# First version of a software-pipelined DLRM tower: gathers, pairwise bilinear interaction in split float32r, and the top MLP, with hand-placed semaphores on all five engines

A Trainium2 kernel in raw Bass, reviewed for correctness before it was run.

## The reference

~~~python
import numpy as np
import jax
import jax.numpy as jnp
def _softmax(x, axis=-1):
    return jax.nn.softmax(x, axis=axis)
def _gelu(x):
    return jax.nn.gelu(x, approximate=True)
def _silu(x):
    return jax.nn.silu(x)
def _sigmoid(x):
    return jax.nn.sigmoid(x)
def _layernorm(x, axis=-1, eps=1e-05):
    m = jnp.mean(x, axis=axis, keepdims=True)
    v = jnp.var(x, axis=axis, keepdims=True)
    return (x - m) / jnp.sqrt(v + eps)
def _scatter_add(tgt, idx, src, axis=0):
    return tgt.at[idx].add(src)
def _segment_sum(src, seg, n):
    return jax.ops.segment_sum(src, seg, n)
kernel_name = 'mk_dlrm_tower_d1_rec_r8_a50d77'
def setup_inputs(seed: int=0):
    np.random.seed(seed)
    _w = jnp.asarray
    def _rec_inputs():
        import jax
        import jax.numpy as jnp
        _tk = jax.random.key(seed)
        dense_ctx = jax.random.normal(jax.random.fold_in(_tk, 190), (2048, 16), jnp.float32)
        ids = jnp.stack([jax.random.randint(jax.random.fold_in(_tk, 200 + f), (2048,), 0, v, jnp.int32) for f, v in enumerate([125000, 12500, 1250, 12500, 1000, 125000, 12500, 1000, 1000, 1250, 1250, 125000, 1250, 12500, 1000, 1250, 1000, 12500, 1250, 12500, 1000, 12500, 12500, 1250, 1000, 1250, 1000, 1250, 1000, 1000, 1000, 1000])], axis=1)
        tbl_0 = 0.05 * jax.random.normal(jax.random.fold_in(_tk, 500 + 0), (125000, 64), jnp.float32)
        tbl_1 = 0.05 * jax.random.normal(jax.random.fold_in(_tk, 500 + 1), (12500, 64), jnp.float32)
        tbl_2 = 0.05 * jax.random.normal(jax.random.fold_in(_tk, 500 + 2), (1250, 64), jnp.float32)
        tbl_3 = 0.05 * jax.random.normal(jax.random.fold_in(_tk, 500 + 3), (12500, 64), jnp.float32)
        tbl_4 = 0.05 * jax.random.normal(jax.random.fold_in(_tk, 500 + 4), (1000, 64), jnp.float32)
        tbl_5 = 0.05 * jax.random.normal(jax.random.fold_in(_tk, 500 + 5), (125000, 64), jnp.float32)
        tbl_6 = 0.05 * jax.random.normal(jax.random.fold_in(_tk, 500 + 6), (12500, 64), jnp.float32)
        tbl_7 = 0.05 * jax.random.normal(jax.random.fold_in(_tk, 500 + 7), (1000, 64), jnp.float32)
        tbl_8 = 0.05 * jax.random.normal(jax.random.fold_in(_tk, 500 + 8), (1000, 64), jnp.float32)
        tbl_9 = 0.05 * jax.random.normal(jax.random.fold_in(_tk, 500 + 9), (1250, 64), jnp.float32)
        tbl_10 = 0.05 * jax.random.normal(jax.random.fold_in(_tk, 500 + 10), (1250, 64), jnp.float32)
        tbl_11 = 0.05 * jax.random.normal(jax.random.fold_in(_tk, 500 + 11), (125000, 64), jnp.float32)
        tbl_12 = 0.05 * jax.random.normal(jax.random.fold_in(_tk, 500 + 12), (1250, 64), jnp.float32)
        tbl_13 = 0.05 * jax.random.normal(jax.random.fold_in(_tk, 500 + 13), (12500, 64), jnp.float32)
        tbl_14 = 0.05 * jax.random.normal(jax.random.fold_in(_tk, 500 + 14), (1000, 64), jnp.float32)
        tbl_15 = 0.05 * jax.random.normal(jax.random.fold_in(_tk, 500 + 15), (1250, 64), jnp.float32)
        tbl_16 = 0.05 * jax.random.normal(jax.random.fold_in(_tk, 500 + 16), (1000, 64), jnp.float32)
        tbl_17 = 0.05 * jax.random.normal(jax.random.fold_in(_tk, 500 + 17), (12500, 64), jnp.float32)
        tbl_18 = 0.05 * jax.random.normal(jax.random.fold_in(_tk, 500 + 18), (1250, 64), jnp.float32)
        tbl_19 = 0.05 * jax.random.normal(jax.random.fold_in(_tk, 500 + 19), (12500, 64), jnp.float32)
        tbl_20 = 0.05 * jax.random.normal(jax.random.fold_in(_tk, 500 + 20), (1000, 64), jnp.float32)
        tbl_21 = 0.05 * jax.random.normal(jax.random.fold_in(_tk, 500 + 21), (12500, 64), jnp.float32)
        tbl_22 = 0.05 * jax.random.normal(jax.random.fold_in(_tk, 500 + 22), (12500, 64), jnp.float32)
        tbl_23 = 0.05 * jax.random.normal(jax.random.fold_in(_tk, 500 + 23), (1250, 64), jnp.float32)
        tbl_24 = 0.05 * jax.random.normal(jax.random.fold_in(_tk, 500 + 24), (1000, 64), jnp.float32)
        tbl_25 = 0.05 * jax.random.normal(jax.random.fold_in(_tk, 500 + 25), (1250, 64), jnp.float32)
        tbl_26 = 0.05 * jax.random.normal(jax.random.fold_in(_tk, 500 + 26), (1000, 64), jnp.float32)
        tbl_27 = 0.05 * jax.random.normal(jax.random.fold_in(_tk, 500 + 27), (1250, 64), jnp.float32)
        tbl_28 = 0.05 * jax.random.normal(jax.random.fold_in(_tk, 500 + 28), (1000, 64), jnp.float32)
        tbl_29 = 0.05 * jax.random.normal(jax.random.fold_in(_tk, 500 + 29), (1000, 64), jnp.float32)
        tbl_30 = 0.05 * jax.random.normal(jax.random.fold_in(_tk, 500 + 30), (1000, 64), jnp.float32)
        tbl_31 = 0.05 * jax.random.normal(jax.random.fold_in(_tk, 500 + 31), (1000, 64), jnp.float32)
        _rk = jax.random.fold_in(_tk, 7)
        W_top1 = 0.0441942 * jax.random.normal(jax.random.fold_in(_tk, 801), (512, 512), jnp.float32)
        W_top2 = 0.0441942 * jax.random.normal(jax.random.fold_in(_tk, 802), (512, 256), jnp.float32)
        W_top3 = 0.0625 * jax.random.normal(jax.random.fold_in(_tk, 803), (256, 1), jnp.float32)
        b_top1 = jnp.zeros((512,), jnp.float32)
        b_top2 = jnp.zeros((256,), jnp.float32)
        return (dense_ctx, ids, tbl_0, tbl_1, tbl_2, tbl_3, tbl_4, tbl_5, tbl_6, tbl_7, tbl_8, tbl_9, tbl_10, tbl_11, tbl_12, tbl_13, tbl_14, tbl_15, tbl_16, tbl_17, tbl_18, tbl_19, tbl_20, tbl_21, tbl_22, tbl_23, tbl_24, tbl_25, tbl_26, tbl_27, tbl_28, tbl_29, tbl_30, tbl_31, W_top1, b_top1, W_top2, b_top2, W_top3)
    dense_ctx, ids, tbl_0, tbl_1, tbl_2, tbl_3, tbl_4, tbl_5, tbl_6, tbl_7, tbl_8, tbl_9, tbl_10, tbl_11, tbl_12, tbl_13, tbl_14, tbl_15, tbl_16, tbl_17, tbl_18, tbl_19, tbl_20, tbl_21, tbl_22, tbl_23, tbl_24, tbl_25, tbl_26, tbl_27, tbl_28, tbl_29, tbl_30, tbl_31, W_top1, b_top1, W_top2, b_top2, W_top3 = _rec_inputs()
    def _L0_rec_setup():
        import jax, jax.numpy as jnp
        import numpy as np
        key = jax.random.key(seed)
        k1, k2 = jax.random.split(key)
        B, F, D = (512, 32, 64)
        P = F * (F - 1) // 2
        x = jax.random.normal(k1, (B, F, D), dtype=jnp.float32)
        W = jax.random.normal(k2, (P, D, D), dtype=jnp.float32) * (1.0 / np.sqrt(D))
        return {'x': x, 'W': W}
    _L0_rec_all = _L0_rec_setup()
    _L0_rec_in = {k: v for k, v in _L0_rec_all.items() if k in ('W',)}
    del _L0_rec_all
    return {'dense_ctx': dense_ctx, 'ids': ids, 'tbl_0': tbl_0, 'tbl_1': tbl_1, 'tbl_2': tbl_2, 'tbl_3': tbl_3, 'tbl_4': tbl_4, 'tbl_5': tbl_5, 'tbl_6': tbl_6, 'tbl_7': tbl_7, 'tbl_8': tbl_8, 'tbl_9': tbl_9, 'tbl_10': tbl_10, 'tbl_11': tbl_11, 'tbl_12': tbl_12, 'tbl_13': tbl_13, 'tbl_14': tbl_14, 'tbl_15': tbl_15, 'tbl_16': tbl_16, 'tbl_17': tbl_17, 'tbl_18': tbl_18, 'tbl_19': tbl_19, 'tbl_20': tbl_20, 'tbl_21': tbl_21, 'tbl_22': tbl_22, 'tbl_23': tbl_23, 'tbl_24': tbl_24, 'tbl_25': tbl_25, 'tbl_26': tbl_26, 'tbl_27': tbl_27, 'tbl_28': tbl_28, 'tbl_29': tbl_29, 'tbl_30': tbl_30, 'tbl_31': tbl_31, 'W_top1': W_top1, 'b_top1': b_top1, 'W_top2': W_top2, 'b_top2': b_top2, 'W_top3': W_top3, 'L0_rec_W': _L0_rec_in['W']}
def reference(dense_ctx, ids, tbl_0, tbl_1, tbl_2, tbl_3, tbl_4, tbl_5, tbl_6, tbl_7, tbl_8, tbl_9, tbl_10, tbl_11, tbl_12, tbl_13, tbl_14, tbl_15, tbl_16, tbl_17, tbl_18, tbl_19, tbl_20, tbl_21, tbl_22, tbl_23, tbl_24, tbl_25, tbl_26, tbl_27, tbl_28, tbl_29, tbl_30, tbl_31, W_top1, b_top1, W_top2, b_top2, W_top3, L0_rec_W):
    import jax
    import jax.numpy as jnp
    def _L0_rec_ref(x, W):
        import jax, jax.numpy as jnp
        import numpy as np
        F = x.shape[1]
        idx_i, idx_j = np.triu_indices(F, k=1)
        xi = x[:, idx_i, :]
        xj = x[:, idx_j, :]
        left = jnp.einsum('bpd,pde->bpe', xi, W)
        out = jnp.sum(left * xj, axis=-1)
        return out
    e = jnp.stack([tbl_0[ids[:, 0]], tbl_1[ids[:, 1]], tbl_2[ids[:, 2]], tbl_3[ids[:, 3]], tbl_4[ids[:, 4]], tbl_5[ids[:, 5]], tbl_6[ids[:, 6]], tbl_7[ids[:, 7]], tbl_8[ids[:, 8]], tbl_9[ids[:, 9]], tbl_10[ids[:, 10]], tbl_11[ids[:, 11]], tbl_12[ids[:, 12]], tbl_13[ids[:, 13]], tbl_14[ids[:, 14]], tbl_15[ids[:, 15]], tbl_16[ids[:, 16]], tbl_17[ids[:, 17]], tbl_18[ids[:, 18]], tbl_19[ids[:, 19]], tbl_20[ids[:, 20]], tbl_21[ids[:, 21]], tbl_22[ids[:, 22]], tbl_23[ids[:, 23]], tbl_24[ids[:, 24]], tbl_25[ids[:, 25]], tbl_26[ids[:, 26]], tbl_27[ids[:, 27]], tbl_28[ids[:, 28]], tbl_29[ids[:, 29]], tbl_30[ids[:, 30]], tbl_31[ids[:, 31]]], axis=1)
    z = _L0_rec_ref(e, L0_rec_W)
    z = z.reshape(z.shape[0], -1)
    h = jnp.concatenate([z, dense_ctx], axis=1)
    h = jnp.maximum(h @ W_top1 + b_top1, 0.0)
    h = jnp.maximum(h @ W_top2 + b_top2, 0.0)
    y = h @ W_top3
    return y
_drawn_inputs = setup_inputs
def setup_inputs(seed=0):
    import zlib
    import numpy as np
    out = dict(_drawn_inputs(seed))
    spreads = {'b_top1': (0.0, 0.1), 'b_top2': (0.0, 0.1)}
    factors = {}
    for name, (base, spread) in spreads.items():
        noise = np.random.default_rng([zlib.crc32(name.encode()), seed]).standard_normal(out[name].shape)
        drawn = base * np.exp(spread * noise) if base else spread * noise
        out[name] = jnp.asarray(drawn.astype(out[name].dtype))
    for name, factor in factors.items():
        out[name] = (out[name] * factor).astype(out[name].dtype)
    return out
~~~

## The kernel

A first version; none has passed the check yet.

The kernel processes the batch in eight blocks of 256 rows. It gathers embedding pairs, transposes them, and forms all 496 bilinear interactions as 256 tiles, using weights and activations split into high and low float32r parts so that the fast matmul keeps near-fp32 accuracy. The first six feature pairs of the next block are turned during the tail of the current block, with the odd blocks' copies kept in `late`. Block 0 has its own start-up placement (`TURN_AT0`, `SPLIT_AT0`), and the MLP of one block runs inside the units of the next.

~~~python
from contextlib import ExitStack
import numpy as np
import concourse.bass as bass
from concourse import mybir
F32 = mybir.dt.float32
F32R = mybir.dt.float32r
U32 = mybir.dt.uint32
ALU = mybir.AluOpType
ACT = mybir.ActivationFunctionType
P = 128
BATCH = 2048
F = 32
D = 64
NB = 256
BLOCKS = BATCH // NB
BANK = 512
SUB = NB // P
PAIRS = F // 2
DENSE = 16
H1, H2 = 512, 256
TILES = [(i, k) for i in range(F - 2, -1, -1) for k in range((i + 1) // 2, PAIRS)]
UNIT = 4
UNITS = len(TILES) // UNIT
ROUNDS = 16
CHUNKS = UNITS // ROUNDS
LSLOTS, PSLOTS = 2, 4
SSLOTS = 4
RAWS = 4
EARLY = 6
WTILES = 8
WCHUNKS = len(TILES) // WTILES
WSTAGES = 3
MLPS = H1 // P + H2 // P + 1
FIRST = {i: min(q for q, t in enumerate(TILES) if t[0] == i) // UNIT for i in range(F - 1)}
LAST = {i: max(q for q, t in enumerate(TILES) if t[0] == i) // UNIT for i in range(F - 1)}
NEED = [n * n // UNIT for n in range(PAIRS)]
SPLIT_AT = [-7, -4, -2] + [max(n - 3, NEED[n] - 5) for n in range(3, PAIRS)]
LOW_AT = [p - 1 for p in SPLIT_AT]
HIGH_AT = [p - 2 for p in SPLIT_AT]
TURN_AT = [min(p - 5, -1) if n < EARLY else max(p - 5, 0) for n, p in enumerate(SPLIT_AT)]
HIGH_AT = [max(h, 0) if n >= EARLY else h for n, h in enumerate(HIGH_AT)]
TURN_AT0 = [max(0, u - 3) for u in NEED]
SPLIT_AT0 = [max(0, u - 2) for u in NEED]
L1_AT, L2_AT, L3_AT = 8, 13, 16
def at(places, places0, r, first, last):
    due = []
    if first:
        due += [(n, 0) for n in range(PAIRS) if places0[n] == r]
    else:
        due += [(n, 0) for n in range(PAIRS) if places[n] >= 0 and places[n] == r]
    if not last:
        due += [(n, 1) for n in range(PAIRS) if places[n] < 0 and places[n] + UNITS == r]
    return due
def dlrm_kernel(nc, ids, tables, w_pairs, dense_t, w_top1, w_dense, b_top1, w_top2, b_top2, w_top3,
                ident_in, sel_in, out):
    ctx = ExitStack()
    with ctx:
        def sb(name, cols, dt=F32):
            return ctx.enter_context(nc.sbuf_tensor(name, [P, cols], dt))
        def ps(name, cols):
            return ctx.enter_context(nc.psum_tensor(name, [P, cols], F32))
        def sem(name):
            return ctx.enter_context(nc.semaphore(name))
        w_split = sb("w_split", len(TILES) * P, F32R)
        late = sb("late", (EARLY + H1 // P + H2 // P) * NB)
        x_main = sb("x_main", PAIRS * NB)
        raw = sb("raw", RAWS * SUB * P)
        x_high = sb("x_high", NB, F32R)
        x_low = sb("x_low", 2 * NB)
        s_high = sb("s_high", SSLOTS * NB, F32R)
        s_low = sb("s_low", SSLOTS * NB, F32R)
        prods = sb("prods", PSLOTS * UNIT * NB)
        z = sb("z", CHUNKS * NB)
        dense = sb("dense", NB)
        w1 = sb("w1", CHUNKS * H1)
        w1d = sb("w1d", H1)
        w2 = sb("w2", (H1 // P) * H2)
        w3 = sb("w3", H2 // P)
        b1 = sb("b1", H1 // P)
        b2 = sb("b2", H2 // P)
        ident = sb("ident", P)
        sel = sb("sel", 62)
        idx = sb("idx", SUB * F, U32)
        h1 = late[:, EARLY * NB:(EARLY + H1 // P) * NB]
        h2 = late[:, (EARLY + H1 // P) * NB:]
        y = h2[0:1, 0:NB]
        wcols = WTILES * P
        left = ps("left", LSLOTS * UNIT * NB)
        z_sum = ps("z_sum", 2 * BANK)
        turned = ps("turned", BANK)
        mlp = ps("mlp", BANK)
        consts_in = sem("consts_in")
        top_in = sem("top_in")
        zeroed = sem("zeroed")
        ids_in = sem("ids_in")
        dense_in = sem("dense_in")
        gathered = [sem(f"gathered{s}") for s in range(RAWS)]
        w_in = [sem(f"w_in{s}") for s in range(WSTAGES)]
        w_rounded = sem("w_rounded")
        w_ready = sem("w_ready")
        x_turned = sem("x_turned")
        x_ready = sem("x_ready")
        high_ready = sem("high_ready")
        low_ready = sem("low_ready")
        s_ready = sem("s_ready")
        left_ready = sem("left_ready")
        prods_ready = sem("prods_ready")
        prods_summed = sem("prods_summed")
        z_ready = sem("z_ready")
        mlp_out = sem("mlp_out")
        mlp_taken = sem("mlp_taken")
        y_out = sem("y_out")
        def x_at(k, parity):
            if parity and k >= PAIRS - EARLY:
                return late, (k - (PAIRS - EARLY)) * NB
            return x_main, k * NB
        def x_pair(k, parity):
            tensor, c = x_at(k, parity)
            return tensor[:, c:c + NB]
        def before(sem_count, first, count):
            return not first or sem_count + count > 0
        block = ctx.enter_context(nc.Block())
        @block.sync
        def _(sp):
            sp.dma_start(ident[:, :], ident_in).then_inc(consts_in, 16)
            sp.dma_start(sel[:, :], sel_in).then_inc(consts_in, 16)
            for c in range(WCHUNKS):
                stage = late[:, (c % WSTAGES) * wcols:(c % WSTAGES + 1) * wcols]
                if c >= WSTAGES:
                    sp.wait_ge(w_ready, c - WSTAGES + 1)
                for half in (0, D):
                    sp.dma_start(stage[half:half + D, :], w_pairs[:, c * wcols:(c + 1) * wcols])\
                        .then_inc(w_in[c % WSTAGES], 16)
            sp.dma_start(w1[:, :].rearrange("p (c n) -> p c n", c=CHUNKS),
                         w_top1.rearrange("(c p) n -> p c n", p=P)).then_inc(top_in, 16)
            sp.dma_start(w2[:, :].rearrange("p (c n) -> p c n", c=H1 // P),
                         w_top2.rearrange("(c p) n -> p c n", p=P)).then_inc(top_in, 16)
            sp.dma_start(w3[:, :], w_top3).then_inc(top_in, 16)
            sp.dma_start(b1[:, :], b_top1).then_inc(top_in, 16)
            sp.dma_start(b2[:, :], b_top2).then_inc(top_in, 16)
            sp.wait_ge(zeroed, 2)
            sp.dma_start(w1d[0:DENSE, :], w_dense).then_inc(top_in, 16)
            sp.dma_start(dense[0:DENSE, :], dense_t[:, 0:NB]).then_inc(dense_in, 16)
            with sp.Fori(1, BLOCKS) as t:
                sp.wait_ge(mlp_out, t * MLPS - MLPS + H1 // P)
                sp.dma_start(dense[0:DENSE, :], dense_t[:, bass.ds(t * NB, NB)]).then_inc(dense_in, 16)
                sp.wait_ge(mlp_taken, t * MLPS)
                sp.dma_start(out[:, bass.ds(t * NB - NB, NB)], y).then_inc(y_out, 16)
            sp.wait_ge(mlp_taken, BLOCKS * MLPS)
            sp.dma_start(out[:, (BLOCKS - 1) * NB:], y).then_inc(y_out, 16)
            sp.wait_ge(y_out, 16 * BLOCKS)
        @block.gpsimd
        def _(pool):
            def gather_block(t, first):
                if not first:
                    for s in range(RAWS):
                        pool.wait_ge(gathered[s], t * (PAIRS // RAWS * 2 * SUB * 16))
                pool.dma_start(idx[:, :], ids[0] if first else ids[bass.ds(t, 1), :, :].rearrange(
                    "a p c -> (a p) c")).then_inc(ids_in, 16)
                pool.wait_ge(ids_in, 16 if first else t * 16 + 16)
                for n in range(PAIRS):
                    if not first or n >= RAWS:
                        pool.wait_ge(x_turned, n - RAWS + 1 if first else t * PAIRS + (n - RAWS + 1))
                    pool.wait_ge(ids_in, 16)
                    for h in range(2):
                        f = 2 * (PAIRS - 1 - n) + h
                        for s in range(SUB):
                            c = ((n % RAWS) * SUB + s) * P + h * D
                            pool.indirect_dma_start(
                                raw[:, c:c + D], None, tables[f],
                                bass.IndirectOffsetOnAxis(ap=idx[:, f * SUB + s:f * SUB + s + 1], axis=0),
                            ).then_inc(gathered[n % RAWS], 16)
            gather_block(0, True)
            with pool.Fori(1, BLOCKS) as t:
                gather_block(t, False)
        @block.tensor
        def _(pe):
            def turn(t, n, ahead):
                g = (t + ahead) * PAIRS + n
                pe.wait_ge(gathered[n % RAWS], (t + ahead) * (PAIRS // RAWS * 2 * SUB * 16)
                           + (n // RAWS + 1) * 2 * SUB * 16)
                if not isinstance(g, int) or g >= 1:
                    pe.wait_ge(x_ready, g)
                for s in range(SUB):
                    c = ((n % RAWS) * SUB + s) * P
                    last = nc.tensor.transpose(turned[:, s * P:(s + 1) * P],
                                               raw[:, c:c + P], ident[:, :])
                last.then_inc(x_turned, 1)
            def multiply(t, r, first):
                if first and r % (WTILES // UNIT) == 0:
                    pe.wait_ge(w_ready, r // (WTILES // UNIT) + 1)
                if not first or r >= LSLOTS:
                    pe.wait_ge(prods_ready, t * UNITS + (r - LSLOTS + 1))
                for a in range(UNIT):
                    q = r * UNIT + a
                    i = TILES[q][0]
                    if a == 0 or i != TILES[q - 1][0]:
                        pe.wait_ge(s_ready, t * (F - 1) + (F - 1 - i))
                    o = left[:, ((r % LSLOTS) * UNIT + a) * NB:((r % LSLOTS) * UNIT + a + 1) * NB]
                    w = w_split[:, q * P:(q + 1) * P]
                    c = (i % SSLOTS) * NB
                    nc.tensor.matmul(o, w, s_high[:, c:c + NB], start=True, stop=False)
                    last = nc.tensor.matmul(o, w, s_low[:, c:c + NB], start=False, stop=True)
                last.then_inc(left_ready, 1)
            def reduce(t, r, first):
                c, s = divmod(r, ROUNDS)
                if s == 0 and (not first or c >= 2):
                    pe.wait_ge(z_ready, t * CHUNKS + (c - 1))
                pe.wait_ge(prods_ready, t * UNITS + (r + 1))
                for g in range(UNIT):
                    last = nc.tensor.matmul(z_sum[32 * g:32 * g + 32, (c % 2) * BANK:(c % 2) * BANK + NB],
                                            sel[:, 30 - 2 * s:62 - 2 * s],
                                            prods[:, ((r % PSLOTS) * UNIT + g) * NB:((r % PSLOTS) * UNIT + g + 1) * NB],
                                            start=(s == 0), stop=(s == ROUNDS - 1))
                last.then_inc(prods_summed, 1)
            def layer1(t, j, once):
                if j == 0:
                    if once:
                        pe.wait_ge(top_in, 16 * 6)
                    pe.wait_ge(z_ready, t * CHUNKS + CHUNKS)
                    pe.wait_ge(dense_in, t * 16 + 16)
                if not once or j:
                    pe.wait_ge(mlp_taken, t * MLPS + j)
                for c in range(CHUNKS):
                    nc.tensor.matmul(mlp[:, 0:NB], w1[:, c * H1 + j * P:c * H1 + (j + 1) * P],
                                     z[:, c * NB:(c + 1) * NB], start=(c == 0), stop=False)
                nc.tensor.matmul(mlp[:, 0:NB], w1d[:, j * P:(j + 1) * P], dense[:, :], start=False, stop=True)\
                    .then_inc(mlp_out, 1)
            def layer2(t, j):
                pe.wait_ge(mlp_taken, t * MLPS + (H1 // P + j))
                for c in range(H1 // P):
                    last = nc.tensor.matmul(mlp[:, 0:NB], w2[:, c * H2 + j * P:c * H2 + (j + 1) * P],
                                            h1[:, c * NB:(c + 1) * NB], start=(c == 0), stop=(c == H1 // P - 1))
                last.then_inc(mlp_out, 1)
            def layer3(t):
                pe.wait_ge(mlp_taken, t * MLPS + H1 // P + H2 // P)
                for c in range(H2 // P):
                    last = nc.tensor.matmul(mlp[0:1, 0:NB], w3[:, c:c + 1], h2[:, c * NB:(c + 1) * NB],
                                            start=(c == 0), stop=(c == H2 // P - 1))
                last.then_inc(mlp_out, 1)
            def top(t, r, once):
                if L1_AT <= r < L1_AT + H1 // P:
                    layer1(t, r - L1_AT, once)
                if L2_AT <= r < L2_AT + H2 // P:
                    layer2(t, r - L2_AT)
                if r == L3_AT:
                    layer3(t)
            def run_block(t, first=False, last=False, once=False):
                for r in range(UNITS):
                    for n, ahead in at(TURN_AT, TURN_AT0, r, first, last):
                        turn(t, n, ahead)
                    multiply(t, r, first)
                    if r % 2:
                        for d in (3, 2):
                            if r >= d:
                                reduce(t, r - d, first)
                            elif not first:
                                reduce(t - 1, r - d + UNITS, once)
                    if not first:
                        top(t - 1, r, once)
            pe.wait_ge(consts_in, 32)
            run_block(0, first=True)
            run_block(1, once=True)
            with pe.Fori(2, BLOCKS - 1) as t:
                run_block(t)
            run_block(BLOCKS - 1, last=True)
            for r in (UNITS - 2, UNITS - 1):
                reduce(BLOCKS - 1, r, False)
            for r in range(UNITS):
                top(BLOCKS - 1, r, False)
        @block.scalar
        def _(act):
            def round_w(c):
                act.wait_ge(w_in[c % WSTAGES], (c // WSTAGES + 1) * 32)
                nc.scalar.copy(w_split[:, c * wcols:(c + 1) * wcols],
                               late[:, (c % WSTAGES) * wcols:(c % WSTAGES + 1) * wcols]).then_inc(w_rounded, 1)
            def take_x(t, n, ahead, parity, first):
                k = PAIRS - 1 - n
                g = (t + ahead) * PAIRS + n
                act.wait_ge(x_turned, g + 1)
                if ahead and first:
                    act.wait_ge(w_ready, WCHUNKS)
                elif not first:
                    act.wait_ge(prods_ready, (t - 1 + ahead) * UNITS if ahead else t * UNITS)
                nc.scalar.copy(x_pair(k, (parity + ahead) % 2), turned[:, 0:NB])\
                    .then_inc(x_ready, 1)
            def high(t, n, ahead, parity):
                g = (t + ahead) * PAIRS + n
                act.wait_ge(x_ready, g + 1)
                if not isinstance(g, int) or g >= 1:
                    act.wait_ge(low_ready, g)
                nc.scalar.copy(x_high[:, :], x_pair(PAIRS - 1 - n, (parity + ahead) % 2)).then_inc(high_ready, 1)
            def split(t, n, ahead, parity, first):
                k = PAIRS - 1 - n
                x = x_pair(k, (parity + ahead) % 2)
                for i in (2 * k + 1, 2 * k):
                    if i > F - 2:
                        continue
                    c = (i % SSLOTS) * NB
                    rows = slice(D, P) if i % 2 else slice(0, D)
                    if i + SSLOTS <= F - 2:
                        act.wait_ge(left_ready, (t + ahead) * UNITS + (LAST[i + SSLOTS] + 1))
                    elif not (first and not ahead):
                        act.wait_ge(left_ready, (t + ahead) * UNITS + (LAST[i % SSLOTS] + 1 - UNITS))
                    nc.scalar.copy(s_high[0:D, c:c + NB], x[rows, :])
                    nc.scalar.copy(s_high[D:P, c:c + NB], x[rows, :])
                    act.wait_ge(low_ready, (t + ahead) * PAIRS + (n + 1))
                    low = x_low[rows, (n % 2) * NB:(n % 2 + 1) * NB]
                    nc.scalar.copy(s_low[0:D, c:c + NB], low)
                    nc.scalar.copy(s_low[D:P, c:c + NB], low).then_inc(s_ready, 1)
            def take_z(t, c, once):
                act.wait_ge(prods_summed, t * UNITS + (c + 1) * ROUNDS)
                if not once:
                    act.wait_ge(mlp_out, (t - 1) * MLPS + H1 // P)
                nc.scalar.copy(z[:, c * NB:(c + 1) * NB], z_sum[:, (c % 2) * BANK:(c % 2) * BANK + NB])\
                    .then_inc(z_ready, 1)
            def relu(t, m, once):
                act.wait_ge(mlp_out, t * MLPS + (m + 1))
                if once and m == 0:
                    act.wait_ge(w_ready, WCHUNKS)
                if m < H1 // P:
                    nc.scalar.activation(h1[:, m * NB:(m + 1) * NB], mlp[:, 0:NB], ACT.Relu, bias=b1[:, m:m + 1])\
                        .then_inc(mlp_taken, 1)
                else:
                    j = m - H1 // P
                    if not once:
                        act.wait_ge(y_out, t * 16)
                    nc.scalar.activation(h2[:, j * NB:(j + 1) * NB], mlp[:, 0:NB], ACT.Relu, bias=b2[:, j:j + 1]).then_inc(mlp_taken, 1)
            def take_y(t, once):
                act.wait_ge(mlp_out, t * MLPS + MLPS)
                nc.scalar.copy(y, mlp[0:1, 0:NB]).then_inc(mlp_taken, 1)
            def top(t, r, once):
                if L1_AT + 1 <= r < L1_AT + 1 + H1 // P:
                    relu(t, r - L1_AT - 1, once)
                if L2_AT + 1 <= r < L2_AT + 1 + H2 // P:
                    relu(t, r - L2_AT - 1 + H1 // P, once)
                if r == L3_AT + 1:
                    take_y(t, once)
            def run_block(t, parity, first=False, last=False, once=False):
                for r in range(UNITS):
                    if first:
                        for c in range(WCHUNKS):
                            if W_AT[c] == r:
                                round_w(c)
                    for n, ahead in at(TURN_AT, TURN_AT0, r, first, last):
                        take_x(t, n, ahead, parity, first)
                    pairs = at(HIGH_AT, SPLIT_AT0, r, first, last)
                    splits = at(SPLIT_AT, SPLIT_AT0, r, first, last)
                    for n, ahead in pairs:
                        high(t, n, ahead, parity)
                        if (n, ahead) in splits:
                            split(t, n, ahead, parity, first)
                    for n, ahead in splits:
                        if (n, ahead) not in pairs:
                            split(t, n, ahead, parity, first)
                    if r == 2 and not first:
                        take_z(t - 1, CHUNKS - 1, once)
                    if r > 2 and r % ROUNDS == 2:
                        take_z(t, r // ROUNDS - 1, first)
                    if not first:
                        top(t - 1, r, once)
            run_block(0, 0, first=True)
            run_block(1, 1, once=True)
            with act.Fori(2, BLOCKS - 2, 2) as t:
                run_block(t, 0)
                run_block(t + 1, 1)
            run_block(BLOCKS - 2, 0)
            run_block(BLOCKS - 1, 1, last=True)
            take_z(BLOCKS - 1, CHUNKS - 1, False)
            for r in range(UNITS):
                top(BLOCKS - 1, r, False)
        @block.vector
        def _(dve):
            def split_w(c):
                dve.wait_ge(w_rounded, c + 1)
                cols = slice(c * wcols, (c + 1) * wcols)
                nc.vector.tensor_tensor(w_split[D:P, cols],
                                        late[D:P, (c % WSTAGES) * wcols:(c % WSTAGES + 1) * wcols],
                                        w_split[D:P, cols].bitcast(F32), ALU.subtract).then_inc(w_ready, 1)
            def low(t, n, ahead, parity, first):
                g = (t + ahead) * PAIRS + n
                dve.wait_ge(high_ready, g + 1)
                if n >= 2:
                    dve.wait_ge(s_ready, (t + ahead) * (F - 1) + 2 * (n - 2) + 1)
                elif not (first and not ahead):
                    dve.wait_ge(s_ready, (t + ahead) * (F - 1) + 2 * (n - 2))
                nc.vector.tensor_tensor(x_low[:, (n % 2) * NB:(n % 2 + 1) * NB],
                                        x_pair(PAIRS - 1 - n, (parity + ahead) % 2),
                                        x_high[:, :].bitcast(F32), ALU.subtract).then_inc(low_ready, 1)
            def products(t, r, parity, first):
                dve.wait_ge(left_ready, t * UNITS + (r + 1))
                if not first or r >= PSLOTS:
                    dve.wait_ge(prods_summed, t * UNITS + (r - PSLOTS + 1))
                a = 0
                while a < UNIT:
                    tensor, c = x_at(TILES[r * UNIT + a][1], parity)
                    b = a + 1
                    while b < UNIT:
                        tb, cb = x_at(TILES[r * UNIT + b][1], parity)
                        if tb is not tensor or cb != c + (b - a) * NB:
                            break
                        b += 1
                    o, l = (r % PSLOTS) * UNIT, (r % LSLOTS) * UNIT
                    last = nc.vector.tensor_tensor(prods[:, (o + a) * NB:(o + b) * NB],
                                                   left[:, (l + a) * NB:(l + b) * NB],
                                                   tensor[:, c:c + (b - a) * NB], ALU.mult)
                    a = b
                last.then_inc(prods_ready, 1)
            def run_block(t, parity, first=False, last=False):
                for r in range(UNITS):
                    if first:
                        for c in range(WCHUNKS):
                            if W_AT[c] == r:
                                split_w(c)
                    for n, ahead in at(LOW_AT, SPLIT_AT0, r, first, last):
                        low(t, n, ahead, parity, first)
                    products(t, r, parity, first)
            nc.vector.memset(w1d[:, :], 0.0).then_inc(zeroed, 1)
            nc.vector.memset(dense[:, :], 0.0).then_inc(zeroed, 1)
            run_block(0, 0, first=True)
            with dve.Fori(1, BLOCKS - 1, 2) as t:
                run_block(t, 1)
                run_block(t + 1, 0)
            run_block(BLOCKS - 1, 1, last=True)
W_AT = [max(0, int(1.4 * c) - 2) for c in range(WCHUNKS)]
def pair_number(i, j):
    return i * (F - 1) - i * (i - 1) // 2 + (j - i - 1)
def kernel(**inputs):
    import concourse.bacc as bacc
    from concourse.bass_utils import run_bass_kernel_spmd
    w = inputs["L0_rec_W"]
    w_pairs = np.zeros((D, len(TILES), 2, D), w.dtype)
    w_top1 = np.zeros((CHUNKS * P, H1), w.dtype)
    for q, (i, k) in enumerate(TILES):
        for h in range(2):
            if 2 * k + h > i:
                p = pair_number(i, 2 * k + h)
                w_pairs[:, q, h, :] = w[p]
                c, s, g = q // (UNIT * ROUNDS), q // UNIT % ROUNDS, q % UNIT
                w_top1[c * P + 32 * g + 2 * s + h] = inputs["W_top1"][p]
    sel = np.zeros((P, 62), w.dtype)
    sel[:D, 30] = 1
    sel[D:, 31] = 1
    ids = np.ascontiguousarray(inputs["ids"].reshape(BLOCKS, SUB, P, F).transpose(0, 2, 3, 1))
    arrays = {
        "ids": ids.reshape(BLOCKS, P, F * SUB),
        "w_pairs": w_pairs.reshape(D, len(TILES) * P),
        "dense_t": np.ascontiguousarray(inputs["dense_ctx"].T),
        "w_top1": w_top1,
        "w_dense": np.ascontiguousarray(inputs["W_top1"][F * (F - 1) // 2:]),
        "b_top1": np.ascontiguousarray(inputs["b_top1"].reshape(H1 // P, P).T),
        "w_top2": np.ascontiguousarray(inputs["W_top2"]),
        "b_top2": np.ascontiguousarray(inputs["b_top2"].reshape(H2 // P, P).T),
        "w_top3": np.ascontiguousarray(inputs["W_top3"].reshape(H2 // P, P).T),
        "ident": np.eye(P, dtype=w.dtype),
        "sel": sel,
    }
    for f in range(F):
        arrays[f"tbl_{f}"] = np.ascontiguousarray(inputs[f"tbl_{f}"])
    nc = bacc.Bacc("TRN2", target_bir_lowering=False, num_devices=1)
    ap = {}
    for name, a in arrays.items():
        dt = U32 if name == "ids" else mybir.dt.from_np(a.dtype)
        ap[name] = nc.dram_tensor(f"in_{name}", a.shape, dt, kind="ExternalInput").ap()
    out = nc.dram_tensor("out_y", (1, BATCH), F32, kind="ExternalOutput").ap()
    dlrm_kernel(nc, ap["ids"], [ap[f"tbl_{f}"] for f in range(F)], ap["w_pairs"], ap["dense_t"], ap["w_top1"],
                ap["w_dense"], ap["b_top1"], ap["w_top2"], ap["b_top2"], ap["w_top3"], ap["ident"], ap["sel"], out)
    arrays["ids"] = arrays["ids"].view(np.uint32)
    result = run_bass_kernel_spmd(nc, [{f"in_{k}": v for k, v in arrays.items()}], core_ids=[0])
    return result.results[0]["out_y"].reshape(BATCH, 1)
~~~

## The check

The check is the build for the chip, then a run in the instruction-level simulator with its race detector on. The run must end, and the outputs must be finite and agree with the reference within bounds. The ways it can end:

A. it passes
B. a data race: two accesses to the same memory (SBUF, PSUM or DRAM) that nothing orders, a PSUM bank conflict among them
C. a semaphore race: a wait that different increments can meet, or an increment or clear that is not ordered with a wait and can change what the wait sees
D. deadlock or hang: instructions wait on each other for ever, whether the build finds the cycle, the simulator stops, or the run times out
E. NaN or inf turns up in an output or on the way
F. wrong values: finite, but they differ from the reference by more than the check allows
G. a read of memory that was never written or still holds another tile's data, or an access out of bounds
H. the build refuses the kernel: no space, an operand or instruction that the hardware rules do not allow, or a check of the builder such as low-precision accumulation
I. the chip stops the program with an error

## The review, before the run

**Shapes and space.**
- `TILES` has 256 entries, so `UNITS` is 64 and `CHUNKS` is 4.
- SBUF adds up to 211,992 bytes per partition. The Trainium skill's SBUF page leaves 224 − 16, about 208 KiB, so it fits with under 1 KiB to spare.
- PSUM takes 4 + 2 + 1 + 1 banks, exactly eight.
- Weight slots for `2*k+h <= i` are zero. `w1d` and `dense` are cleared before their 16 rows arrive, ordered by `zeroed`. No unwritten read was found.

**PSUM.**
- Each `left` group finishes before the next `start=True` in its bank. The four `z_sum` groups sit in separate quadrants.
- Bank reuse is ordered: `left` by `prods_ready >= r-1`, `z_sum` by `z_ready >= c-1`, `turned` by `x_ready >= g`, and `mlp` by `mlp_taken`.

**Weight staging.** There are three stages and two DMAs per `w_in`, with a wait for 32 per use. Refill waits `w_ready >= c-2`, which follows both the ACT and the DVE read. `W_AT[c] <= 2c`, so no unit waits for a chunk scheduled after it.

**Gathers.** Four DMAs share `gathered[n % RAWS]`, and the waits are for the full 64. Slot reuse waits on `x_turned`. `idx` is reloaded only after all earlier gathers have landed.

**x_high, x_low and s slots.** `high` waits `low_ready >= g`. The slot waits through `LAST` are right. In `low`, the wait `2 * (n - 2)` for n < 2 in later blocks is two short: pair 14 ends at `t*31-2`, not `t*31-4`. ACT issues `high` for that pair after the earlier splits, so `high_ready` covers it.

**Start of block 0.** ACT's split of pair 2 waits `left_ready >= 1`. Unit 0 needs only `s_ready >= 3`, which pairs 0 and 1 supply. Units 0 to 51 proceed.

**Least trusted place: the seam from block 0's placement to the look-ahead.** `turn` requires strict order of g through `pe.wait_ge(x_ready, g)`, since `turned` is one bank. In steady state the turns of pairs 6 to 15 fall at 0, 2, 6, 10, 15, 20, 26, 32, 39, 46. The next block's pairs 0 to 5 follow at 52, 55, 57, 59, 60, 61, so g rises monotonically.

Block 0 draws its own pairs from `TURN_AT0 = [max(0, u - 3) for u in NEED]`. `NEED[15]` is 225 // 4 = 56, so pair 15 turns at r = 53. `at` also adds the look-ahead entries in block 0. `TURN_AT[0]` is min(-7 - 5, -1) = -12, so block 1's pair 0 turns at r = 52, one unit before block 0's pair 15.

At r = 52 PE runs `turn(0, 0, 1)` with g = 16.
- PE waits `x_ready >= 16`. Only pairs 0 to 14 have been turned and taken, so `x_ready` is 15.
- The sixteenth increment needs pair 15's transpose, which PE issues at r = 53, behind this wait.
- ACT at r = 52 is in `take_x(0, 0, 1)`, waiting `x_turned >= 17` while the count is 15.
- DVE waits `left_ready >= 53`, and `multiply(0, 52)` sits behind the blocked turn.
- The gather for g = 16 needs only `x_turned >= 13`, so Pool supplies data but cannot free PE.

No other code increments `x_ready` or `x_turned`, so nothing breaks the cycle. The later look-ahead placements in block 0 (high at 55, low at 56, split at 57) do follow `SPLIT_AT0[15]` = 54. Only the turn is inverted.

**Numerics.** The high and low parts of both operands are multiplied, and the reductions and MLP run in fp32. No concern was found.

**What could come first.** The tight SBUF total or a builder rule on float32r or column tiles could refuse the kernel. No unordered access was found before unit 52.

Chances: A 2%, B 3%, C 1%, D 87%, E 0.5%, F 1%, G 0.5%, H 4.5%, I 0.5%.

Forecast: D

## The result

The version deadlocked.

~~~text
DeadlockException: Deadlock detected!
simulate(): machine quiescent with 9 timeline(s) still parked — deadlock:
  core 0 I-1556: parked on DeviceAcquire { device: Engine { engine: PE, component: WAIT_STAGE }, role: OTHER, parts: DeviceParts { mask: 65535, mode: 0 } }
  core 0 I-1556: parked on SemWait { wait: SyncWait { sync_type: semaphore, id: 115, ant_name: Some("x_ready"), wait_mode: sem_ge_imm, wait_value: Some(16), wait_reg: None }, receive_overhead_ns: 29 }
  core 0 I-1557: parked on DeviceAcquire { device: Engine { engine: PE, component: WAIT_STAGE }, role: OTHER, parts: DeviceParts { mask: 65535, mode: 0 } }
  core 0 I-1560: parked on DeviceAcquire { device: Engine { engine: PE, component: WAIT_STAGE }, role: OTHER, parts: DeviceParts { mask: 65535, mode: 0 } }
  core 0 I-475: parked on SemWait { wait: SyncWait { sync_type: semaphore, id: 114, ant_name: Some("x_turned"), wait_mode: sem_ge_reg, wait_value: None, wait_reg: Some("Pool_tmp_421") }, receive_overhead_ns: 8 }
  core 0 I-5648: parked on SemWait { wait: SyncWait { sync_type: semaphore, id: 114, ant_name: Some("x_turned"), wait_mode: sem_ge_imm, wait_value: Some(17), wait_reg: None }, receive_overhead_ns: 4 }
  core 0 I-7768: parked on SemWait { wait: SyncWait { sync_type: semaphore, id: 119, ant_name: Some("left_ready"), wait_mode: sem_ge_imm, wait_value: Some(53), wait_reg: None }, receive_overhead_ns: 11 }
  core 0 I-9046: parked on SemWait { wait: SyncWait { sync_type: semaphore, id: 123, ant_name: Some("mlp_out"), wait_mode: sem_ge_reg, wait_value: None, wait_reg: Some("SP_tmp_162") }, receive_overhead_ns: 0 }
  Core 0: PE waits for ACT, ACT waits for PE.
  The program has branches, so an instruction said to be still to come may never run.
  Core 0: PE is stuck at I-1556 (Matmult, kernel.py:186): x_ready (Sem115) is 15 and must be >= 16. ACT I-5649 (TensorCopy, kernel.py:285) would add 1, but comes 1 instruction after I-5648, where ACT is stuck; 80 more instructions would add to it.
  Core 0: ACT is stuck at I-5648 (EventSemaphore, just before kernel.py:285): x_turned (Sem114) is 15 and must be >= 17. PE I-1557 (Matmult, kernel.py:186) would add 1, but comes 1 instruction after I-1556, where PE is stuck; 48 more instructions would add to it.
  Core 0: PL is stuck at I-475 (EventSemaphore, just before kernel.py:169): x_turned (Sem114) is 15 and must be >= 16. PE I-1557 (Matmult, kernel.py:186) would add 1, but comes 1 instruction after I-1556, where PE is stuck; 48 more instructions would add to it.
[cut]
~~~

## The repair

A later version passed the same check. Against the failing version:

~~~diff
--- before.py
+++ after.py
@@ -33,23 +33,25 @@
 MLPS = H1 // P + H2 // P + 1
 FIRST = {i: min(q for q, t in enumerate(TILES) if t[0] == i) // UNIT for i in range(F - 1)}
 LAST = {i: max(q for q, t in enumerate(TILES) if t[0] == i) // UNIT for i in range(F - 1)}
+SPLIT_AT = {}
+for i in range(F - 2, -1, -1):
+    had = LAST[i + SSLOTS] if i + SSLOTS <= F - 2 else LAST[i % SSLOTS] - UNITS
+    SPLIT_AT[i] = max(FIRST[i] - 5, had, SPLIT_AT.get(i + 1, -UNITS))
 NEED = [n * n // UNIT for n in range(PAIRS)]
-SPLIT_AT = [-7, -4, -2] + [max(n - 3, NEED[n] - 5) for n in range(3, PAIRS)]
-LOW_AT = [p - 1 for p in SPLIT_AT]
-HIGH_AT = [p - 2 for p in SPLIT_AT]
-TURN_AT = [min(p - 5, -1) if n < EARLY else max(p - 5, 0) for n, p in enumerate(SPLIT_AT)]
-HIGH_AT = [max(h, 0) if n >= EARLY else h for n, h in enumerate(HIGH_AT)]
-TURN_AT0 = [max(0, u - 3) for u in NEED]
-SPLIT_AT0 = [max(0, u - 2) for u in NEED]
+START = [SPLIT_AT[min(2 * (PAIRS - 1 - n) + 1, F - 2)] for n in range(PAIRS)]
+LOW_AT = [p - 1 for p in START]
+HIGH_AT = [p - 2 if n < EARLY else max(p - 2, 0) for n, p in enumerate(START)]
+TURN_AT = [-12, -9, -7, -5, -4, -3] + [max(p - 5, 0) for p in START[EARLY:]]
+TURN_AT0 = [min(max(0, u - 3), UNITS + TURN_AT[0] - 2) for u in NEED]
+HIGH_AT0 = [max(0, u - 2) for u in NEED]
+SPLIT_AT0 = {i: HIGH_AT0[PAIRS - 1 - i // 2] for i in range(F - 1)}
 L1_AT, L2_AT, L3_AT = 8, 13, 16
 def at(places, places0, r, first, last):
-    due = []
-    if first:
-        due += [(n, 0) for n in range(PAIRS) if places0[n] == r]
-    else:
-        due += [(n, 0) for n in range(PAIRS) if places[n] >= 0 and places[n] == r]
+    own = places0 if first else places
+    order = sorted(own, reverse=True) if isinstance(own, dict) else range(len(own))
+    due = [(n, 0) for n in order if own[n] == r and own[n] >= 0]
     if not last:
-        due += [(n, 1) for n in range(PAIRS) if places[n] < 0 and places[n] + UNITS == r]
+        due += [(n, 1) for n in order if places[n] < 0 and places[n] + UNITS == r]
     return due
 def dlrm_kernel(nc, ids, tables, w_pairs, dense_t, w_top1, w_dense, b_top1, w_top2, b_top2, w_top3,
                 ident_in, sel_in, out):
@@ -290,24 +292,21 @@
                 if not isinstance(g, int) or g >= 1:
                     act.wait_ge(low_ready, g)
                 nc.scalar.copy(x_high[:, :], x_pair(PAIRS - 1 - n, (parity + ahead) % 2)).then_inc(high_ready, 1)
-            def split(t, n, ahead, parity, first):
-                k = PAIRS - 1 - n
-                x = x_pair(k, (parity + ahead) % 2)
-                for i in (2 * k + 1, 2 * k):
-                    if i > F - 2:
-                        continue
-                    c = (i % SSLOTS) * NB
-                    rows = slice(D, P) if i % 2 else slice(0, D)
-                    if i + SSLOTS <= F - 2:
-                        act.wait_ge(left_ready, (t + ahead) * UNITS + (LAST[i + SSLOTS] + 1))
-                    elif not (first and not ahead):
-                        act.wait_ge(left_ready, (t + ahead) * UNITS + (LAST[i % SSLOTS] + 1 - UNITS))
-                    nc.scalar.copy(s_high[0:D, c:c + NB], x[rows, :])
-                    nc.scalar.copy(s_high[D:P, c:c + NB], x[rows, :])
-                    act.wait_ge(low_ready, (t + ahead) * PAIRS + (n + 1))
-                    low = x_low[rows, (n % 2) * NB:(n % 2 + 1) * NB]
-                    nc.scalar.copy(s_low[0:D, c:c + NB], low)
-                    nc.scalar.copy(s_low[D:P, c:c + NB], low).then_inc(s_ready, 1)
+            def split(t, i, ahead, parity, first):
+                n = PAIRS - 1 - i // 2
+                x = x_pair(i // 2, (parity + ahead) % 2)
+                c = (i % SSLOTS) * NB
+                rows = slice(D, P) if i % 2 else slice(0, D)
+                if i + SSLOTS <= F - 2:
+                    act.wait_ge(left_ready, (t + ahead) * UNITS + (LAST[i + SSLOTS] + 1))
+                elif not (first and not ahead):
+                    act.wait_ge(left_ready, (t + ahead) * UNITS + (LAST[i % SSLOTS] + 1 - UNITS))
+                nc.scalar.copy(s_high[0:D, c:c + NB], x[rows, :])
+                nc.scalar.copy(s_high[D:P, c:c + NB], x[rows, :])
+                act.wait_ge(low_ready, (t + ahead) * PAIRS + (n + 1))
+                low = x_low[rows, (n % 2) * NB:(n % 2 + 1) * NB]
+                nc.scalar.copy(s_low[0:D, c:c + NB], low)
+                nc.scalar.copy(s_low[D:P, c:c + NB], low).then_inc(s_ready, 1)
             def take_z(t, c, once):
                 act.wait_ge(prods_summed, t * UNITS + (c + 1) * ROUNDS)
                 if not once:
@@ -344,15 +343,16 @@
                                 round_w(c)
                     for n, ahead in at(TURN_AT, TURN_AT0, r, first, last):
                         take_x(t, n, ahead, parity, first)
-                    pairs = at(HIGH_AT, SPLIT_AT0, r, first, last)
+                    highs = at(HIGH_AT, HIGH_AT0, r, first, last)
                     splits = at(SPLIT_AT, SPLIT_AT0, r, first, last)
-                    for n, ahead in pairs:
+                    for i, ahead in splits:
+                        if (PAIRS - 1 - i // 2, ahead) not in highs:
+                            split(t, i, ahead, parity, first)
+                    for n, ahead in highs:
                         high(t, n, ahead, parity)
-                        if (n, ahead) in splits:
-                            split(t, n, ahead, parity, first)
-                    for n, ahead in splits:
-                        if (n, ahead) not in pairs:
-                            split(t, n, ahead, parity, first)
+                        for i, far in splits:
+                            if (PAIRS - 1 - i // 2, far) == (n, ahead):
+                                split(t, i, far, parity, first)
                     if r == 2 and not first:
                         take_z(t - 1, CHUNKS - 1, once)
                     if r > 2 and r % ROUNDS == 2:
@@ -412,7 +412,7 @@
                         for c in range(WCHUNKS):
                             if W_AT[c] == r:
                                 split_w(c)
-                    for n, ahead in at(LOW_AT, SPLIT_AT0, r, first, last):
+                    for n, ahead in at(LOW_AT, HIGH_AT0, r, first, last):
                         low(t, n, ahead, parity, first)
                     products(t, r, parity, first)
             nc.vector.memset(w1d[:, :], 0.0).then_inc(zeroed, 1)
~~~

## Which parts matter

Each of these was run through the same check:

- only the part of the repair at lines 36 to 52 (from `NEED = [n * n // UNIT for n in range(PAIRS)]`) of the failing version: was refused by the build ("IndexError: list index out of range /   line 273, in dlrm_kernel: @block.scalar /   line 364, in _: run_block(0, 0, first=True)")
- only the part of the repair at lines 293 to 310 (from `def split(t, n, ahead, parity, first):`) of the failing version: deadlocked, as before
- the repair without its part at lines 347 to 355 (from `pairs = at(HIGH_AT, SPLIT_AT0, r, first, last)`) of the failing version: was refused by the build ("IndexError: list index out of range /   line 273, in dlrm_kernel: @block.scalar /   line 361, in _: run_block(0, 0, first=True)")
- the repair without its part at lines 415 to 415 (from `for n, ahead in at(LOW_AT, SPLIT_AT0, r, first, last):`) of the failing version: was refused by the build ("IndexError: list index out of range /   line 372, in dlrm_kernel: @block.vector /   line 420, in _: run_block(0, 0, first=True)")

## Why

**The lines.** Each pair turn has a number, `g = (t + ahead) * PAIRS + n`. `turned` is a single PSUM bank, so the waits assume the turns are issued in rising g. PE waits `pe.wait_ge(x_ready, g)` and ACT waits `act.wait_ge(x_turned, g + 1)`. The order actually issued comes from two tables that were never compared:

- `TURN_AT0 = [max(0, u - 3) for u in NEED]` places block 0's own pairs. `NEED[14]` is 49 and `NEED[15]` is 56, so pair 14 turns at unit 46 and pair 15 at unit 53.
- `TURN_AT` places the look-ahead pairs. Entry 0 is min(-7 - 5, -1) = -12, and -12 + 64 = 52.

So in block 0, block 1's pair 0 (g = 16) is issued at unit 52, one unit before block 0's pair 15 (g = 15).

**How the message comes about.** After unit 46, fifteen pairs (g = 0 to 14) have been turned and copied, so `x_turned` and `x_ready` are both 15.

- PE's code order is: g = 16's two transposes at unit 52, then `multiply(0, 52)`, then g = 15's transposes at unit 53. It parks on the first transpose, I-1556, with `x_ready` at 15 and 16 needed.
- ACT's code order is the same: g = 16's copy at unit 52, then g = 15's copy at unit 53. It parks at I-5648, with `x_turned` at 15 and 17 needed.
- The next `x_ready` increment is ACT's copy I-5649, just behind that wait. The next `x_turned` increment is PE's second transpose I-1557, just behind PE's. Even I-1557 would only bring `x_turned` to 16. The count 17 also needs pair 15's transposes, which come later still on PE.

The rest follow from this. DVE waits `left_ready` 53, which is `multiply(0, 52)`, behind PE's turn. Pool waits `x_turned` 16, which is `t * PAIRS + (n - RAWS + 1)` at t = 1, n = 3. SP waits `mlp_out` for block 0's MLP, which PE runs only during block 1.

**What the repair does.** The line `TURN_AT0 = [min(max(0, u - 3), UNITS + TURN_AT[0] - 2) for u in NEED]` caps block 0's turns at 64 - 12 - 2 = 50. Pair 15 now turns at 50, after pair 14 at 46 and before g = 16 at 52. The six look-ahead entries keep their old values, -12 to -3. This cures the fault, because issue order matches g again and no wait was removed.

The other lines change placement in another way. `SPLIT_AT` and `SPLIT_AT0` become dictionaries by feature, `split` takes a feature, and a split is placed no earlier than the last use of its slot. By the code, none of that reorders the turns.

**What the part runs settle.** They do not isolate the capping line.

- Three were refused with an IndexError. In all three the code shows why: an old call such as `at(HIGH_AT, SPLIT_AT0, r, first, last)` takes feature keys up to 30 from the dictionary and indexes a 16-entry list. Those edits are needed because the tables changed type.
- The new `split` alone deadlocked. But the old callers hand it a pair number, so at unit 0 it would wait for `LAST[4] + 1` = 49 multiplies. That run may have stopped elsewhere, and its tool text is not printed.

A smaller change the code supports for this fault is to cap the old `TURN_AT0` alone at 50, leaving the rest as it was (not run). Whether another stall would follow is not shown.

## On a chip

It would hang on a chip as well: PE and ACT wait on semaphore counts that only instructions behind their own waits can supply, and nothing else increments them. This rests on the code, and on the Trainium skill's "Debugging Trainium Hangs", which lists unsatisfiable semaphore waits as a cause of kernel hangs. No chip run is shown.

## The review in hindsight

The forecast was right, and the tool's counts match the review's: `x_ready` 15 against 16, `x_turned` 15 against 17, `left_ready` 53. The deciding step was to evaluate both tables to numbers and compare them at the seam: `TURN_AT[0]` gives unit 52 and `TURN_AT0[15]` gives 53, while `pe.wait_ge(x_ready, g)` demands rising g.

One sentence is right but skips a step. "The sixteenth increment needs pair 15's transpose" does not say through which wait. A semaphore only counts, and the next increment in ACT's code order is the copy for g = 16 itself, I-5649. What holds it is the wait for `x_turned` 17, two turns ahead of the count. Pair 15 enters as one of those two turns. The cycle and the forecast are unaffected.

## What to carry to other kernels

When waits are computed from a sequence number, list the numbers in the order in which the code issues them and check that they rise, especially where a special first-trip schedule meets look-ahead work for the next trip. Two placement tables that are each monotonic can still cross once they are merged. When a table changes its key or type, check every caller that indexes another table with its keys; here a half-applied change was refused with an IndexError.
